# A change to a kernel

A Trainium2 kernel in raw Bass. Each change is traced through the code before it is run; then its result is given, and at the end why.

## The inputs

From the reference program:

~~~python
kernel_name = 'mk_xattn_ffn_d2_seqx_r8_1077e9'
~~~

The reference program's inputs, by name, type and shape:

~~~text
x: float32 [4, 256, 256]
ctx_2048: float32 [4, 1601, 256]
pos_BxS2: int32 [4, 1601]
itok_BxS_4096_4607: int32 [4, 256]
itok_BxS_0_1023: int32 [4, 256]
L0_xattn_Wq: float32 [2048, 256]
L0_xattn_Wk: float32 [512, 256]
L0_xattn_Wv: float32 [512, 256]
L0_xattn_Wo: float32 [256, 2048]
L0_xattn_q_norm_w: float32 [128]
L0_xattn_k_norm_w: float32 [128]
L0_ffn_gate_w: float32 [256, 32]
L0_ffn_w_gate: float32 [32, 256, 176]
L0_ffn_w_up: float32 [32, 256, 176]
L0_ffn_w_down: float32 [32, 176, 256]
L0_ffn_sw_gate: float32 [256, 352]
L0_ffn_sw_up: float32 [256, 352]
L0_ffn_sw_down: float32 [352, 256]
L1_xattn_W_kvc: float32 [256, 64]
L1_xattn_W_dq: float32 [256, 96]
L1_xattn_W_uq: float32 [96, 2048]
L1_xattn_W_qr: float32 [96, 1024]
L1_xattn_W_uk: float32 [64, 2048]
L1_xattn_W_kr: float32 [64, 64]
L1_xattn_W_uv: float32 [64, 2048]
L1_xattn_W_o: float32 [2048, 256]
L1_ffn_gate_w: float32 [256, 768]
L1_ffn_up_w: float32 [256, 768]
L1_ffn_down_w: float32 [768, 256]
L1_ffn_gate_scale: float32 [768]
L1_ffn_up_scale: float32 [768]
L1_ffn_down_scale: float32 [256]
~~~

## The kernel

This version passes the check below. Parts that the changes do not touch are left out, as marked.

~~~python
import concourse.bass as bass
from concourse import mybir
from contextlib import ExitStack
import numpy as np
F32 = mybir.dt.float32
BF16 = mybir.dt.bfloat16
I32 = mybir.dt.int32
U32 = mybir.dt.uint32
F16 = mybir.dt.float16
ALU = mybir.AluOpType
ACT = mybir.ActivationFunctionType
AX = mybir.AxisListType
P = 128
B, S, D = 4, 256, 256
TOK = B * S
TT = TOK // P
CTX = 1601
DC = D // P
KVH, REP, HD = 4, 4, 128
NK = S + CTX
# ... lines 21 to 28 left out
PI_DOWN = float(np.nextafter(np.float32(np.pi), np.float32(0)))
# ... lines 30 to 33 left out
H1, HD1, KVC, QC, R1 = 16, 128, 64, 96, 64
LOOKBACK = 8
WIN = LOOKBACK + 1
ROW = KVC + R1
CT = -(-CTX // P)
TAB_ROWS = LOOKBACK + CTX + LOOKBACK
BQ = P // H1
BLOCKS = TOK // BQ
BK = BQ * WIN
STEP_BLOCKS = 4
NEG = -1e30
SCALE1 = 1.0 / float(np.sqrt(np.float32(HD1 + R1)))
RH = R1 // 2
NSTEP = BLOCKS // STEP_BLOCKS
# ... lines 48 to 69 left out
def wait(eng, sem, value):
    if not isinstance(value, int) or value > 0:
        eng.wait_ge(sem, value)
def prepare(nc, t, x):
    with Scope(nc, "prep") as sc:
# ... lines 75 to 92 left out
        kvcT, wkr = sc.sb("kvcT", [KVC, D]), sc.sb("wkr", [KVC, R1])
# ... lines 94 to 101 left out
        mean_ps = sc.ps("mean_sum", [1, KVC])
        names = ["x_in", "small_in", "table_in", "t_out", "mean_out", "edge_out", "w_hi", "w_lo", "kv_hi", "kv_lo0", "kv_lo1", "xT_done", "xT_used",
# ... lines 104 to 108 left out
        with nc.Block() as block:
            @block.sync
            def _(sp):
# ... lines 112 to 115 left out
                for dst, src in ((wcat[:, :, 0:KVC], "kvc_l"), (kvcT[:, :], "kvcT_l"), (wkr[:, :], "wkr_l"), (cos[:, :, :], "cosk_l"), (sin[:, :, :], "sink_l")):
# ... lines 117 to 122 left out
                for b in range(B):
                    for r0 in (b * TAB_ROWS, b * TAB_ROWS + LOOKBACK + CTX):
                        sp.dma_start(t["ktab_s"][r0:r0 + LOOKBACK, :], edge[:, :]).then_inc(s["edge_out"], 16)
                for b in range(B):
# ... lines 127 to 132 left out
                    if b == 0:
                        sp.wait_ge(s["w_lo"], 1)
# ... lines 135 to 139 left out
                    sp.dma_start(t["ktab_s"][base + full:base + CTX, :], rows[0:CTX - full, b % 2, CT - 1, :]).then_inc(rows_out[b % 2], 16)
# ... lines 141 to 154 left out
            def _(pe):
# ... lines 156 to 170 left out
                for b in range(B):
# ... lines 172 to 174 left out
                    for j in range(CT):
                        q, m = divmod(j, 4)
# ... lines 177 to 185 left out
                    for j in range(CT):
                        last = nc.tensor.matmul(mean_ps[:, :], ones[:, :], rows[:, b % 2, j, 0:KVC], start=j == 0, stop=j == CT - 1)
                    last.then_inc(s["mean_done"], 1)
            @block.scalar
            def _(act):
                def weight(i):
# ... lines 192 to 194 left out
                    nc.scalar.activation(whl[i % 2][:, 0, :], w32[i % 2][:, :], ACT.Copy).then_inc(s["w_hi"], 1)
                def weight_out(i):
                    _, dst, n = WEIGHTS[i]
                    act.wait_ge(s["w_hi"], i + 1)
                    act.wait_ge(s["w_lo"], i + 1)
# ... lines 200 to 202 left out
                def high(b):
                    for n in (2 * b, 2 * b + 1):
# ... lines 205 to 208 left out
                        nc.scalar.activation(kv32[:, b % 2, :, o:o + P], xT_ps[n % 2][:, :, :], ACT.Copy).then_inc(s["xT_used"], 1)
# ... lines 210 to 212 left out
                    for c in range(DC):
                        nc.scalar.activation(kvhl[:, b % 2, 0, c, :], kv32[:, b % 2, c, :], ACT.Copy).then_inc(s["kv_hi"], 1)
                def values(b):
                    wait(act, rows_out[b % 2], 32 * (b // 2))
                    for q in range(GROUPS_K):
                        m = min(4, CT - 4 * q)
                        act.wait_ge(s["k_done"], GROUPS_K * b + q + 1)
                        nc.scalar.activation(rows[:, b % 2, 4 * q:4 * q + m, 0:KVC], ps[(GROUPS_K * b + q) % 2][:, 0:m, 0:KVC],
                                             ACT.Copy).then_inc(s["k_values"], 1)
                def mean_row(b):
                    act.wait_ge(s["mean_done"], b + 1)
                    act.wait_ge(s["filled"], 5)
                    nc.scalar.activation(mean[:, b, 0:KVC], mean_ps[:, :], ACT.Copy, scale=1.0 / CTX).then_inc(s["mean_ready"], 1)
                high(0)
                act.wait_ge(s["wkr_done"], 1)
                nc.scalar.activation(wcat[:, :, KVC:ROW], w_ps[:, :, :], ACT.Copy).then_inc(s["wcat_ready"], 1)
# ... lines 229 to 253 left out
            def _(pool):
# ... lines 255 to 262 left out
                def weight_low(i):
                    n = WEIGHTS[i][2]
                    pool.wait_ge(s["w_hi"], i + 1)
                    nc.gpsimd.tensor_tensor(whl[i % 2][:, 1, :], w32[i % 2][:, :], whl[i % 2][:, 0, :], ALU.subtract).then_inc(s["w_lo"], 1)
# ... lines 267 to 272 left out
            def _(dve):
# ... lines 274 to 286 left out
                def link(ins):
                    steps[0] += 1
                    ins.then_inc(s["angle"], 1)
                    dve.wait_ge(s["angle"], steps[0])
# ... lines 291 to 293 left out
                def rope(b):
                    for q in range(GROUPS_K):
# ... lines 296 to 300 left out
                        out = rows[:, b % 2, 4 * q:4 * q + m, KVC:ROW]
                        tile = slice(4 * q, 4 * q + m)
                        u = turned[:, g % 2, 0:m, :]
                        V.tensor_tensor(out, bank[:, 0:m, KVC:ROW], cos[:, tile, :], ALU.mult).then_inc(s["rope"], 1)
                        V.tensor_tensor(u[:, :, 0:RH], bank[:, 0:m, KVC + RH:ROW], sin[:, tile, 0:RH], ALU.mult).then_inc(s["rope"], 1)
                        V.tensor_tensor(u[:, :, RH:R1], bank[:, 0:m, KVC:KVC + RH], sin[:, tile, RH:R1], ALU.mult).then_inc(s["rope"], 1)
# ... lines 307 to 313 left out
                for b in range(B):
                    link(V.tensor_tensor(ang[:, b, :, :], pos[:, b * KT:(b + 1) * KT].unsqueeze(2).to_broadcast([P, KT, HALF]),
                                         invf[:, :].unsqueeze(1).to_broadcast([P, KT, HALF]), ALU.mult))
# ... lines 317 to 348 left out
def tasks_of(place, prep, first, last):
    found = []
    for kind, n in place:
# ... lines 352 to 354 left out
        elif kind in ("AT", "WO"):
            if not last:
                found.append((kind, n, 0))
        elif prep:
            found.append((kind, n, 1))
    return found
def projected(i, prep):
    return [x for place in SLOTS[i - 1] for x in place if x[0] in ("KV", "Q")] if i and prep else []
def attend(nc, t, x, groups=GROUPS):
    with Scope(nc, "att") as sc:
# ... lines 365 to 383 left out
        V = sc.sb("V", [P, 2, KT, 2, HD], BF16)
# ... lines 385 to 394 left out
        windows = sc.sb("windows", [P, 2, WIN * ROW])
# ... lines 396 to 399 left out
        names = ["const", "pad", "kv_done", "kvraw_ready", "vhi_ready", "k_ss", "v_lo", "q_done", "qraw_ready", "q_ss",
                 "kt_done", "kt_hi", "kt_lo", "qt_done", "qt_hi", "qt_lo", "at_done", "at_hi", "at_lo",
# ... lines 402 to 407 left out
        DONE = {"KV": "kv_done", "Q": "q_done", "KT": "kt_done", "QT": "qt_done", "AT": "at_done", "WO": "wo_done"}
# ... lines 409 to 426 left out
        with nc.Block() as block:
# ... lines 428 to 452 left out
            def _(pe):
                before = []
                def task(kind, n, ahead, g, u):
# ... lines 456 to 471 left out
                    elif kind == "Q":
# ... lines 473 to 478 left out
                    elif kind == "KT":
# ... lines 480 to 482 left out
                    elif kind == "QT":
# ... lines 484 to 486 left out
                    elif kind == "AT":
# ... lines 488 to 531 left out
                def slot(i, g, u, first, prep, last):
                    ahead, amid, behind = (tasks_of(place, prep, first, last) for place in SLOTS[i])
# ... lines 534 to 577 left out
            def rope(eng, order, kind, n, g, par, first=False):
# ... lines 579 to 587 left out
                else:
                    m, raw, weight, ss, out = REP, qraw[:, n, :, :], qw, qss[:, n, :], qp[:, n, :, :]
                    shape = [P, m, HALF]
                    cos, sin = (tab[:, par, a, n:n + 1, :].to_broadcast(shape) for a in range(2))
                    eng.wait_ge(s["qraw_ready"], nth("Q", n, g))
                a, b, c = scaled[:, 0:m, :], cosd[:, 0:m, :], sind[:, 0:m, :]
                eng.tensor_tensor(a, raw[:, 0:m, :], weight[:, :].unsqueeze(1).to_broadcast([P, m, HD]), ALU.mult).then_inc(linked, 1)
                step(1)
                eng.tensor_tensor(b.rearrange("p m (e f) -> p m e f", e=2), a.rearrange("p m (e f) -> p m e f", e=2),
                                  cos.unsqueeze(2).to_broadcast([P, m, 2, HALF]), ALU.mult).then_inc(linked, 1)
# ... lines 598 to 613 left out
                if kind == "KV":
                    wait(eng, s["kt_done"], nth("KT", n // 2, g - 1))
                else:
                    wait(eng, s["qt_done"], nth("QT", n, g - 1))
                eng.tensor_tensor(out, b, scale.unsqueeze(2).to_broadcast([P, m, HD]), ALU.mult)\
                    .then_inc(s["kp_done" if kind == "KV" else "qp_done"], 1)
            @block.scalar
            def _(act):
                def task(kind, n, ahead, g, u):
# ... lines 623 to 627 left out
                    if kind == "KV":
# ... lines 629 to 632 left out
                        nc.scalar.activation(kvraw[:, n % 4, 0:m, :], bank[:, 0:m, :], ACT.Copy).then_inc(s["kvraw_ready"], 1)
                    elif kind == "Q":
                        wait(act, s["qp_done"], nth("Q", n, gt - 1))
                        nc.scalar.activation(qraw[:, n, :, :].rearrange("p h d -> p (h d)"), aux[:, :], ACT.Copy).then_inc(s["qraw_ready"], 1)
                    else:
                        hi, _ = halves(kind, n, gt, par)
                        nc.scalar.activation(hi, aux[:, 0:hi.shape[-1]], ACT.Copy).then_inc(s[kind.lower() + "_hi"], 1)
                def values_high(kind, n, gt, par):
                    if kind == "KV":
# ... lines 642 to 645 left out
                        nc.scalar.activation(V[:, par, 2 * n:2 * n + m, 0, :], kvraw[:, n % 4, 0:m, HD:2 * HD], ACT.Copy).then_inc(s["vhi_ready"], 1)
                def probs_high(tile, i, j):
                    act.wait_ge(s["pt_done"], NB * tile + j + 1)
                    m = quad(j)
                    nc.scalar.activation(pT[:, i % 2, 0, 4 * j:4 * j + m, :], pT_ps[j % 2][:, 0:m, :], ACT.Copy).then_inc(s["pt_hi"], 1)
# ... lines 651 to 656 left out
                def output(tile, i):
                    act.wait_ge(s["pv_done"], tile + 1)
                    act.wait_ge(s["rinv_ready"], tile + 1)
                    nc.scalar.activation(attn[:, i, :], out_ps[:, i % 2, :], ACT.Copy, scale=rinv[:, i % 4:i % 4 + 1]).then_inc(s["o_done"], 1)
                def slot(i, g, u, first, prep, last):
                    ahead, amid, behind = (tasks_of(place, prep, first, last) for place in SLOTS[i])
# ... lines 663 to 695 left out
            def _(dve):
# ... lines 697 to 710 left out
                def raw_rows(kind, n, gt, par):
# ... lines 712 to 722 left out
                    elif kind == "Q":
# ... lines 724 to 728 left out
                def row_max(tile, i):
                    for k, (lo, n) in enumerate(BANKS):
                        dve.wait_ge(s["qk_done"], NB * tile + k + 1)
                        nc.vector.reduce_max(mx[:, i % 2, k:k + 1], scores[:, lo:lo + n], AX.X).then_inc(s["bank_max"], 1)
                    dve.wait_ge(s["bank_max"], NB * tile + NB)
                    nc.vector.tensor_reduce(negmax[:, i % 4:i % 4 + 1], mx[:, i % 2, :], AX.X, ALU.max, negate=True).then_inc(s["negmax_ready"], 1)
                def row_sum(tile, i):
                    dve.wait_ge(s["exp_done"], NB * tile + NB)
                    nc.vector.reduce_sum(rsum[:, i % 4:i % 4 + 1], es[:, i % 4, :], AX.X).then_inc(s["sum_ready"], 1)
# ... lines 738 to 744 left out
                def slot(i, g, u, first, prep, last):
                    ahead, amid, behind = (tasks_of(place, prep, first, last) for place in SLOTS[i])
# ... lines 747 to 768 left out
                nc.vector.tensor_scalar(segt[:, :], segt[:, :], 0.0, float(CTX - 1 + LOOKBACK), ALU.max, ALU.min).then_inc(s["row_ready"], 1)
                dve.wait_ge(s["row_ready"], 2)
                for b in range(B):
                    tiles = slice(b * TT // B, (b + 1) * TT // B)
                    nc.vector.tensor_scalar(first_row[:, tiles], segt[:, tiles], float(b * TAB_ROWS), None, ALU.add).then_inc(s["row_ready"], 1)
# ... lines 774 to 782 left out
            def _(pool):
# ... lines 784 to 807 left out
                def store(n):
                    pool.wait_ge(gathered[n % 2], 16 * (n // 2 + 1))
                    pool.dma_start(t["near_s"][n * P * WIN:(n + 1) * P * WIN, :].rearrange("(p j) c -> p (j c)", j=WIN), windows[:, n % 2, :]).then_inc(stored[n % 2], 16)
# ... lines 811 to 836 left out
for _name, _width in (("tri", P), ("before", E_ALL), ("upto", E_ALL), ("lane", P), ("slot", NSLOT), ("tokm", TT), ("spare", NSLOT), ("zero", D)):
    CONST[_name] = slice(sum(c.stop - c.start for c in CONST.values()), sum(c.stop - c.start for c in CONST.values()) + _width)
NCONST = CONST["zero"].stop
NCAST = CONST["upto"].stop
SPAN = 512
STEPS = TOK // SPAN
def normalize(nc, t, name, x, hhl, h32=None, loads=(), rows=None):
    with Scope(nc, name) as sc:
# ... lines 845 to 849 left out
        with nc.Block() as block:
# ... lines 851 to 875 left out
            def _(act):
                for n in range(TT):
                    act.wait_ge(s["t_done"], n + 1)
                    if h32 is not None:
                        nc.scalar.activation(h32[:, :, n * P:(n + 1) * P], ps[n % 4][:, :, :], ACT.Copy).then_inc(s["t_lo"], 1)
                        continue
                    nc.scalar.activation(hhl[:, 0, :, n * P:(n + 1) * P], ps[n % 4][:, :, :], ACT.Copy).then_inc(s["t_hi"], 1)
# ... lines 883 to 898 left out
def route(nc, t, x, h32, sel, selb, gates, wabs, wvo, loads):
    with Scope(nc, "route") as sc:
        gw = sc.sb("gw", [P, DC, E_ALL])
        logit, sig = (sc.sb(n, [P, TT, E_ALL]) for n in ("logit", "sig"))
        strict, same, pa, pb = (sc.sb(n, [P, TT, E_ALL]) for n in ("strict", "same", "pa", "pb"))
# ... lines 904 to 907 left out
        uqT, ukT, uvT, wo1 = (sc.sb(n, [P, H1, w]) for n, w in (("uqT", QC), ("ukT", KVC), ("uvT", KVC), ("wo1", D)))
# ... lines 909 to 914 left out
        with nc.Block() as block:
            @block.tensor
            def _(pe):
# ... lines 918 to 923 left out
                for i in range(2):
                    for m in range(8):
                        h = 8 * i + m
                        last = nc.tensor.matmul(a_ps[i][0:QC, m * KVC:(m + 1) * KVC], uqT[:, h, :], ukT[:, h, :], start=True, stop=True)
                    last.then_inc(s["a_done"], 1)
                for h in range(H1):
                    wait(pe, s["a_used"], h - 1)
                    last = nc.tensor.matmul(a_ps[(h + 2) % 4][0:KVC, 0:D], uvT[:, h, :], wo1[:, h, :], start=True, stop=True)
                    last.then_inc(s["a_done"], 1)
            @block.scalar
            def _(act):
                act.wait_ge(s["step"], 1)
                nc.scalar.activation(sig[:, :, :], logit[:, :, :], ACT.Sigmoid).then_inc(s["sig_ready"], 1)
                for i in range(2):
                    act.wait_ge(s["a_done"], i + 1)
                    nc.scalar.activation(wabs[:, 8 * i:8 * i + 8, :], a_ps[i][0:QC, :].rearrange("p (m k) -> p m k", m=8), ACT.Copy).then_inc(s["a_used"], 1)
                for h in range(H1):
                    act.wait_ge(s["a_done"], h + 3)
                    nc.scalar.activation(wvo[KVC * (h % 2):KVC * (h % 2) + KVC, h // 2, :], a_ps[(h + 2) % 4][0:KVC, 0:D], ACT.Copy).then_inc(s["a_used"], 1)
            @block.vector
            def _(dve):
                steps = [0]
                V = nc.vector
                def link(ins):
                    steps[0] += 1
                    ins.then_inc(s["step"], 1)
                    dve.wait_ge(s["step"], steps[0])
                def wide(ap, n):
                    return ap.to_broadcast([P, TT, n])
                def choose(vals, n, k, width, out):
# ... lines 954 to 956 left out
                    link(V.tensor_tensor(st, v, wide(best[:, :, k - 1:k], n), ALU.is_gt))
                    link(V.tensor_tensor(eq, v, wide(best[:, :, k - 1:k], n), ALU.is_equal))
                    link(V.reduce_sum(few[:, :], st, AX.X))
                    link(V.tensor_scalar(few[:, :], few[:, :], -1.0, float(k), ALU.mult, ALU.add))
# ... lines 961 to 967 left out
                    link(V.tensor_tensor(a, a, wide(few[:, :].unsqueeze(2), n), ALU.is_le))
# ... lines 969 to 973 left out
                link(V.tensor_reduce(gmax[:, :, 0:GRP], logit[:, :, :].rearrange("p t (g e) -> p t g e", g=GRP), AX.X, ALU.max))
                choose(gmax, GRP, TOP_GRP, 8, gsel[:, :, :])
                dve.wait_ge(s["sig_ready"], 1)
                spread = gsel[:, :, :].unsqueeze(3).to_broadcast([P, TT, GRP, EPG])
# ... lines 978 to 984 left out
                link(V.reduce_sum(few[:, :], pa[:, :, :], AX.X))
                link(V.reciprocal(few[:, :], few[:, :]))
                link(V.tensor_tensor(gates[:, :, :], pa[:, :, :], wide(few[:, :].unsqueeze(2), E_ALL), ALU.mult))
def experts(nc, t, x, wabs, wvo, wq):
    with Scope(nc, "moe") as sc:
# ... lines 990 to 1038 left out
        with nc.Block() as block:
# ... lines 1040 to 1082 left out
            def _(pe):
                def rank_and_count():
# ... lines 1085 to 1095 left out
                    nc.tensor.matmul(base_ps, tiles_of[:, :], cast[0:E_ALL, CONST["before"]], start=True, stop=True)
                    nc.tensor.matmul(last_ps, cast[0:E_ALL, CONST["upto"]], tiles_of[:, 0:E_ALL], start=True, stop=True).then_inc(s["base_done"], 1)
# ... lines 1098 to 1156 left out
            def _(act):
# ... lines 1158 to 1161 left out
                def rows_turned(i):
                    act.wait_ge(s["xt_done"], i + 1)
                    wait(act, s["up_done"], SHARED + i - 2)
                    nc.scalar.activation(xT[:, i % 3, :, :], xt_ps[i % 2][:, 0:DC * P].rearrange("p (c n) -> p c n", c=DC), ACT.Copy).then_inc(s["xt_sb"], 1)
                def result(i):
                    act.wait_ge(s["y_done"], SHARED + i + 1)
                    wait(act, stored[i % YRING], 16 * (i // YRING))
                    nc.scalar.activation(ysb[:, i % YRING, :], y_ps[i % 2][:, 0:D], ACT.Copy).then_inc(s["y_sb"], 1)
# ... lines 1170 to 1177 left out
            def _(dve):
                V = nc.vector
                steps = [0]
                def link(ins):
                    steps[0] += 1
                    ins.then_inc(s["index"], 1)
                    dve.wait_ge(s["index"], steps[0])
                def wide(ap):
                    return ap.to_broadcast([P, TT, E_ALL])
                def tiles_and_slots():
# ... lines 1188 to 1197 left out
                    link(V.scalar_tensor_tensor(v[:, :, :], rank_ps, -1.0, wide(base[:, :].unsqueeze(1)), ALU.mult, ALU.add))
# ... lines 1199 to 1205 left out
                    link(V.scalar_tensor_tensor(lane_no[:, :, :], tile_no[:, :, :], -float(P), slot[:, :, :], ALU.mult, ALU.add))
                    dve.wait_ge(s["expert_done"], 1)
                    V.tensor_scalar(expert_of[:, :], expert_ps[0:1, :], float(E_ALL - 1), None, ALU.min).then_inc(s["expert_ready"], 1)
                def hot(n):
                    wait(dve, s["table_part"], n - 1)
                    for k in range(TOPK):
                        V.tensor_scalar(lane_hot[:, n % 2, k, :], const[:, CONST["lane"]], lane_no[:, n, k:k + 1], None, ALU.is_equal)
                        tok = CONST["tokm"].start + n
                        V.tensor_scalar(tile_hot[:, n % 2, k, 0, :], const[:, CONST["slot"]], tile_no[:, n, k:k + 1], const[:, tok:tok + 1], ALU.is_equal, ALU.mult)
                        last = V.tensor_scalar(tile_hot[:, n % 2, k, 1, :], const[:, CONST["slot"]], tile_no[:, n, k:k + 1], float(k - TOPK), ALU.is_equal, ALU.mult)
                    last.then_inc(s["hot"], 1)
                def token_table():
                    dve.wait_ge(s["table_part"], TT)
                    V.tensor_scalar(token_row[:, :], token_ps[:, 0:NSLOT], float(EMPTY), None, ALU.add).then_inc(s["table_ready"], 1)
                    link(V.tensor_scalar(turn_no[:, :], token_ps[:, NSLOT:2 * NSLOT], float(TOK), float(UNUSED), ALU.mult, ALU.add))
                    link(V.scalar_tensor_tensor(spare[:, :], turn_no[:, :], float(UNUSED), const[:, CONST["spare"]], ALU.is_equal, ALU.mult))
                    link(V.tensor_tensor(turn_no[:, :], turn_no[:, :], spare[:, :], ALU.add))
                    link(V.tensor_scalar(spare[:, :], token_ps[:, 0:NSLOT], 0.0, float(EMPTY), ALU.is_lt, ALU.mult))
# ... lines 1224 to 1239 left out
                def shares(k):
# ... lines 1241 to 1244 left out
                    then(V.tensor_tensor(hit[:, :, :], v[:, :, :], wide(first8[:, :, k:k + 1]), ALU.is_equal), 1)
                    then(V.tensor_tensor(hit[:, :, :], hit[:, :, :], gates[:, :, :], ALU.mult), 2)
                    then(V.reduce_sum(share[:, :, k], hit[:, :, :], AX.X), 3)
                def quantize(n):
# ... lines 1249 to 1251 left out
                        ins.then_inc(s["quant"], 1)
                        dve.wait_ge(s["quant"], done + k)
                    then(V.tensor_scalar(magic[:, :].bitcast(I32), w.bitcast(I32), 0x7F800000, None, ALU.bitwise_and), 1)
                    then(V.tensor_scalar(magic[:, :], magic[:, :], 2.0 ** -6, 1.5 * 2 ** 20, ALU.max, ALU.mult), 2)
                    then(V.tensor_tensor(y8[:, :], w, magic[:, :], ALU.add), 3)
                    then(V.tensor_tensor(y8[:, :], y8[:, :], magic[:, :], ALU.subtract), 4)
                    then(V.tensor_scalar(over[:, :], y8[:, :], E4M3_MAX, 3e38, ALU.is_gt, ALU.mult), 5)
                    then(V.tensor_scalar(magic[:, :], y8[:, :], -E4M3_MAX, 3e38, ALU.is_lt, ALU.mult), 6)
                    then(V.tensor_tensor(over[:, :], over[:, :], magic[:, :], ALU.add), 7)
                    then(V.tensor_scalar(over[:, :], over[:, :], 10.0, None, ALU.mult), 8)
                    then(V.scalar_tensor_tensor(y8[:, :], y8[:, :], 1.0, over[:, :], ALU.mult, ALU.add), 9)
                    then(V.tensor_tensor(wq_flat[:, part], y8[:, :], over[:, :], ALU.subtract), QUANT_STEPS)
                def add_row(q):
                    n, k = divmod(q, TOPK)
                    if k == 0:
                        dve.wait_ge(back[n % 2], 16 * (n // 2 + 1))
                    dve.wait_ge(s["added"], SHARED + q)
                    V.scalar_tensor_tensor(x[:, n, :], y6[:, n % 2, k, :], share[:, n, k:k + 1], x[:, n, :], ALU.mult, ALU.add).then_inc(s["added"], 1)
                tiles_and_slots()
                part = 0
                for j in range(JOBS + 2):
                    if j < TT:
                        hot(j)
                    if j < JOBS:
                        hidden(j)
                    if 0 <= j - 2 < SHARED:
                        add_shared(j - 2)
                    if 0 <= j - 1 < JOBS:
                        hidden_turned(j - 1)
                    if j == TT:
                        token_table()
                    if SHARED + 4 <= j < SHARED + 4 + TOPK:
                        shares(j - SHARED - 4)
                    if j >= SHARED + 12 and j % 2 == 0 and part < PARTS:
                        if part == 0:
                            dve.wait_ge(s["w8_in"], 16)
                        quantize(part)
                        part += 1
                assert part == PARTS
                dve.wait_ge(s["share_step"], 3 * TOPK)
                for q in range(TT * TOPK):
                    add_row(q)
def window_attention(nc, t, x, hhl, wabs, wvo):
    with Scope(nc, "win") as sc:
        HB = 2
        DEPTH = 10
        wdq32, wdq = sc.sb("wdq32", [P, DC, QC]), sc.sb("wdq", [P, 2, DC, QC], BF16)
        wqr32, wqt32 = sc.sb("wqr32", [QC, H1, R1]), sc.sb("wqt32", [QC, H1, R1])
        parts = [sc.sb(f"parts{i}", [QC, 2, H1, R1], BF16) for i in range(3)]
        cosq, sinq = sc.sb("cosq", [P, S]), sc.sb("sinq", [P, S])
        qc = sc.sb("qc", [QC, 2, TOK], BF16)
        qT = sc.sb("qT", [P, TOK, H1])
        cq, sq = sc.sb("cq", [P, 2, SPAN]), sc.sb("sq", [P, 2, SPAN])
        ident = sc.sb("ident", [P, P])
        own = sc.sb("own", [P, BK])
        own1 = sc.sb("own1", [P, BK])
        seg_i, seg = sc.sb("seg_i", [P, BLOCKS], I32), sc.sb("seg", [P, BLOCKS])
        place = sc.sb("place", [P, WIN])
        key = sc.sb("key", [P, BLOCKS, WIN])
        bad = sc.sb("bad", [P, BLOCKS, WIN])
        none = sc.sb("none", [P, BLOCKS])
        keep = sc.sb("keep", [P, BLOCKS])
        near = sc.sb("near", [BK + 1, DEPTH, STEP_BLOCKS, ROW])
        keyT = sc.sb("keyT", [P, 2, STEP_BLOCKS, BK])
        picked = sc.sb("picked", [P, 2, STEP_BLOCKS, BK])
        sc9 = sc.sb("sc9", [P, 3, STEP_BLOCKS, WIN])
        top = sc.sb("top", [P, 2, STEP_BLOCKS])
# ... lines 1319 to 1329 stand in the diff
        b8 = [sc.ps(f"b{i}", [P, 512]) for i in range(8)]
        with nc.Block() as block:
            @block.sync
            def _(sp):
                for n in range(NSTEP):
                    wait(sp, s["o_done"], n - DEPTH + 1)
                    rows = t["near_s"][n * STEP_BLOCKS * BK:(n + 1) * STEP_BLOCKS * BK, :]
                    sp.dma_start(near[0:BK, n % DEPTH, :, :], rows.rearrange("(m p) c -> p m c", m=STEP_BLOCKS)).then_inc(near_in[n % DEPTH], 16)
                    b = n * B // NSTEP
                    sp.dma_start(near[BK:BK + 1, n % DEPTH, :, :], t["mean_s"][b:b + 1, :].unsqueeze(1).to_broadcast([1, STEP_BLOCKS, ROW])).then_inc(near_in[n % DEPTH], 16)
            @block.tensor
            def _(pe):
                pe.wait_ge(s["in_"], 160)
                pe.wait_ge(s["w_lo"], 1)
                for f in range(HB):
                    for c in range(DC):
                        for a, w in ((0, 0), (0, 1), (1, 0)):
# ... lines 1347 to 1362 stand in the diff
                        for a, w in ((0, 0), (0, 1), (1, 0)):
# ... lines 1364 to 1371 stand in the diff
                    for m in range(STEP_BLOCKS):
                        last = nc.tensor.transpose(b8[n % 2][:, m * BK:(m + 1) * BK], near[0:BK, n % DEPTH, m, :], ident[0:BK, 0:BK])
# ... lines 1374 to 1381 stand in the diff
                        last = nc.tensor.matmul(b8[2 + n % 2][:, m * BK:(m + 1) * BK], qT[:, t0:t0 + BQ, :].rearrange("p t h -> p (t h)"),
                                                keyT[:, n % 2, m, :], start=True, stop=True)
                    last.then_inc(s["sc_done"], 1)
                def turn(n):
                    pe.wait_ge(s["pr_ready"], n + 1)
                    pe.wait_ge(s["pr_mean"], n + 1)
                    wait(pe, s["pt_ready"], n - 1)
                    for m in range(STEP_BLOCKS):
                        last = nc.tensor.transpose(b8[4 + n % 2][0:BK + 1, m * P:(m + 1) * P], pr[:, n % 3, m, :], ident[:, :])
                    last.then_inc(s["pt_done"], 1)
                def value(n):
                    pe.wait_ge(s["pt_ready"], n + 1)
                    wait(pe, s["o_used"], 2 * n)
                    for m in range(STEP_BLOCKS):
                        last = nc.tensor.matmul(b8[6][0:KVC, m * P:(m + 1) * P], near[:, n % DEPTH, m, 0:KVC], prT[:, n % 2, m, :], start=True, stop=True)
                    last.then_inc(s["o_done"], 1)
                def project(n):
                    pe.wait_ge(s["o_used"], 2 * TSTEP * (n + 1))
                    wait(pe, s["added"], n)
                    for hp in range(H1 // 2):
                        last = nc.tensor.matmul(b8[7][:, 0:D], ol[:, n % 2, hp, :], wvo[:, hp, :], start=hp == 0, stop=hp == H1 // 2 - 1)
                    last.then_inc(s["y_done"], 1)
                keys(0)
                keys(1)
                for n in range(NSTEP + 5):
                    if n < NSTEP:
                        score(n)
                    if 3 <= n < NSTEP + 3:
                        turn(n - 3)
                    if n + 2 < NSTEP:
                        keys(n + 2)
                    if 4 <= n < NSTEP + 4:
                        value(n - 4)
                    if 5 <= n and (n - 4) % TSTEP == 0:
                        project((n - 4) // TSTEP - 1)
            @block.scalar
            def _(act):
                act.wait_ge(s["in_"], 160)
                nc.scalar.activation(wdq[:, 0, :, :], wdq32[:, :, :], ACT.Copy).then_inc(s["w_hi"], 1)
                for i, w in enumerate((wabs, wqr32, wqt32)):
                    nc.scalar.activation(parts[i][:, 0, :, :], w[:, :, :], ACT.Copy).then_inc(s["parts_hi"], 1)
# ... lines 1423 to 1433 stand in the diff
                    nc.scalar.activation(keyT[:, n % 2, :, :].rearrange("p m k -> p (m k)"), b8[n % 2][:, 0:STEP_BLOCKS * BK], ACT.Copy).then_inc(s["kt_ready"], 1)
                def exps(n):
                    act.wait_ge(s["rest"], 3 * n + 3)
                    nc.scalar.activation(sc9[:, n % 3, :, :], sc9[:, n % 3, :, :], ACT.Exp).then_inc(s["e_ready"], 1)
                def copy_weights(n):
                    act.wait_ge(s["pt_done"], n + 1)
                    wait(act, s["o_done"], n - 1)
                    nc.scalar.activation(prT[:, n % 2, :, :].rearrange("p m k -> p (m k)"), b8[4 + n % 2][0:BK + 1, :], ACT.Copy).then_inc(s["pt_ready"], 1)
                def copy_out(n):
                    act.wait_ge(s["o_done"], n + 1)
                    tile, t0 = n // TSTEP, n % TSTEP * STEP_BLOCKS * BQ
                    if n % TSTEP == 0:
                        wait(act, s["y_done"], tile - 1)
                    src = b8[6][0:KVC, :].rearrange("p (t g e) -> p e g t", g=H1 // 2, e=2)
                    for e in range(2):
                        nc.scalar.activation(ol[KVC * e:KVC * e + KVC, tile % 2, :, t0:t0 + STEP_BLOCKS * BQ], src[:, e, :, :], ACT.Copy).then_inc(s["o_used"], 1)
                copy_keys(0)
                copy_keys(1)
                for n in range(NSTEP + 4):
                    if 3 <= n < NSTEP + 3:
                        copy_weights(n - 3)
                    if n + 2 < NSTEP:
                        copy_keys(n + 2)
                    if 4 <= n:
                        copy_out(n - 4)
                    if n < NSTEP:
                        exps(n)
            @block.gpsimd
            def _(pool):
                pool.wait_ge(s["in_"], 160)
# ... lines 1464 to 1475 stand in the diff
                    nc.gpsimd.tensor_tensor(pr[:, n % 3, :, 0:BK].rearrange("p m (q j) -> p m q j", j=WIN),
                                            own1[:, :].rearrange("p (q j) -> p q j", j=WIN).unsqueeze(1).to_broadcast([P, STEP_BLOCKS, BQ, WIN]),
                                            sc9[:, n % 3, :, :].unsqueeze(2).to_broadcast([P, STEP_BLOCKS, BQ, WIN]), ALU.mult).then_inc(s["pr_ready"], 1)
            @block.vector
            def _(dve):
                V = nc.vector
                dve.wait_ge(s["in_"], 160)
                dve.wait_ge(s["w_hi"], 1)
                V.tensor_tensor(wdq[:, 1, :, :], wdq32[:, :, :], wdq[:, 0, :, :], ALU.subtract).then_inc(s["w_lo"], 1)
                dve.wait_ge(s["parts_hi"], 1)
                V.tensor_tensor(parts[0][:, 1, :, :], wabs[:, :, :], parts[0][:, 0, :, :], ALU.subtract).then_inc(s["parts_lo0"], 1)
                for f in range(HB):
                    dve.wait_ge(s["qc_hi"], f + 1)
                    cols = slice(f * SPAN, (f + 1) * SPAN)
                    V.tensor_tensor(qc[:, 1, cols], b8[f][0:QC, :], qc[:, 0, cols], ALU.subtract).then_inc(s["qc_lo"], 1)
                steps = [0]
                def link(ins):
# ... lines 1493 to 1513 stand in the diff
                    V.tensor_tensor(picked[:, n % 2, :, :], b8[2 + n % 2][:, 0:STEP_BLOCKS * BK].rearrange("p (m k) -> p m k", m=STEP_BLOCKS),
                                    own[:, :].unsqueeze(1).to_broadcast([P, STEP_BLOCKS, BK]), ALU.mult).then_inc(s["picked_"], 1)
                    dve.wait_ge(s["picked_"], n + 1)
                    blocks = slice(STEP_BLOCKS * n, STEP_BLOCKS * n + STEP_BLOCKS)
                    w = sc9[:, n % 3, :, :]
                    link(V.reduce_sum(w, picked[:, n % 2, :, :].rearrange("p m (q j) -> p m j q", j=WIN), AX.X))
                    V.tensor_tensor(w, w, bad[:, blocks, :], ALU.add).then_inc(s["rest"], 1)
                    dve.wait_ge(s["rest"], 3 * n + 1)
                    V.tensor_reduce(top[:, n % 2, :], w, AX.X, ALU.max).then_inc(s["rest"], 1)
                    dve.wait_ge(s["rest"], 3 * n + 2)
                    V.tensor_tensor(w, w, top[:, n % 2, :].unsqueeze(2).to_broadcast([P, STEP_BLOCKS, WIN]), ALU.subtract).then_inc(s["rest"], 1)
                def weigh(n):
                    blocks = slice(STEP_BLOCKS * n, STEP_BLOCKS * n + STEP_BLOCKS)
                    w = sc9[:, n % 3, :, :]
                    total = top[:, n % 2, :]
                    dve.wait_ge(s["e_ready"], n + 1)
                    link(V.reduce_sum(total, w, AX.X))
                    link(V.reciprocal(total, total))
                    link(V.tensor_tensor(total, total, keep[:, blocks], ALU.mult))
                    V.tensor_tensor(w, w, total.unsqueeze(2).to_broadcast([P, STEP_BLOCKS, WIN]), ALU.mult).then_inc(s["w_ready"], 1)
                    wait(dve, s["pt_done"], n - 2)
                    V.tensor_copy(pr[:, n % 3, :, BK:BK + 1], none[:, blocks].unsqueeze(2)).then_inc(s["pr_mean"], 1)
                for n in range(NSTEP + 5):
                    if n < NSTEP:
                        pick(n)
                    if 1 <= n < NSTEP + 1:
                        weigh(n - 1)
                    if 5 <= n and (n - 4) % TSTEP == 0:
                        tile = (n - 4) // TSTEP - 1
                        dve.wait_ge(s["y_done"], tile + 1)
                        V.tensor_tensor(x[:, tile, :], b8[7][:, 0:D], x[:, tile, :], ALU.add).then_inc(s["added"], 1)
def feed_forward(nc, t, x, hhl, wq):
    with Scope(nc, "ffn") as sc:
        scales, dscale = sc.sb("scales", [P, 2, FC]), sc.sb("dscale", [P, D])
        silu, h = sc.sb("silu", [P, 2, SPAN]), sc.sb("h", [P, 2, SPAN])
        hs = sc.sb("hs", [P, 2, FC, TOK], BF16)
        y = sc.sb("y", [P, 2, D])
        gate_w, up_w = (wq[:, k, :].rearrange("p (c n) -> p c n", c=DC) for k in (0, 1))
        down_w = wq[:, 2, :].rearrange("p (c n) -> p c n", c=FC)
        s = {n: sc.sem(n) for n in ["in_", "up_done", "silu_done", "h_done", "h_hi", "h_lo", "y_done", "scaled", "added", "out_"]}
        normalize(nc, t, "norm4", x, hhl, None, [(scales[:, :, :], t["scales_l"], s["in_"]), (dscale[:, :], t["dscale_l"], s["in_"])])
        up_ps = [sc.ps(f"up{i}", [P, SPAN]) for i in range(4)]
        y_ps = [sc.ps(f"y{i}", [P, D]) for i in range(2)]
        with nc.Block() as block:
            @block.sync
            def _(sp):
                for n in range(TT):
                    sp.wait_ge(s["added"], n + 1)
                    sp.dma_start(t["out_l"][n], x[:, n, :]).then_inc(s["out_"], 16)
                sp.wait_ge(s["out_"], 16 * TT)
            @block.tensor
            def _(pe):
                for f in range(STEPS):
                    for k in range(FC):
                        q = FC * f + k
                        wait(pe, s["h_done"], q - 1)
                        for g, w in enumerate((gate_w, up_w)):
                            for c in range(DC):
                                for a in range(2):
                                    last = nc.tensor.matmul(up_ps[2 * (q % 2) + g][:, :], w[:, c, k * P:(k + 1) * P], hhl[:, a, c, f * SPAN:(f + 1) * SPAN],
                                                            start=(c, a) == (0, 0), stop=(c, a) == (DC - 1, 1))
                            last.then_inc(s["up_done"], 1)
                for n in range(TT):
                    pe.wait_ge(s["h_lo"], FC * (n * P // SPAN + 1))
                    wait(pe, s["scaled"], n - 1)
                    for k in range(FC):
# ... lines 1580 to 1584 left out
            def _(act):
                act.wait_ge(s["in_"], 32)
                for f in range(STEPS):
                    for k in range(FC + 1):
# ... lines 1589 to 1593 left out
                        if k:
                            act.wait_ge(s["h_done"], q)
                            nc.scalar.activation(hs[:, 0, k - 1, f * SPAN:(f + 1) * SPAN], h[:, (q - 1) % 2, :], ACT.Copy).then_inc(s["h_hi"], 1)
            @block.vector
            def _(dve):
                dve.wait_ge(s["in_"], 32)
                for f in range(STEPS):
                    for k in range(FC + 1):
# ... lines 1602 to 1608 left out
                        if k:
                            dve.wait_ge(s["h_hi"], q)
                            cols = slice(f * SPAN, (f + 1) * SPAN)
# ... lines 1612 to 1618 left out
def program(nc, t):
# ... lines 1620 to 1630 left out
    scratch("near_s", [TOK * WIN, ROW], F32)
    with Scope(nc, "all") as top:
# ... lines 1633 to 1635 left out
        with Scope(nc, "rest") as rest:
            hhl = rest.sb("hhl", [P, 2, DC, TOK], BF16)
            wq = rest.sb("wq", [P, 3, DC * FI], BF16)
            wabs, wvo = rest.sb("wabs", [QC, H1, KVC]), rest.sb("wvo", [P, H1 // 2, D])
# ... lines 1640 to 1642 left out
def layout(i):
# ... lines 1644 to 1646 left out
    ctx[..., :CTX] = np.asarray(i["ctx_2048"]).transpose(0, 2, 1).reshape(B, DC, P, CTX).transpose(0, 2, 1, 3)
# ... lines 1648 to 1670 left out
    wqr = np.asarray(i["L1_xattn_W_qr"]).reshape(QC, H1, R1)
    seg_ids = np.asarray(i["itok_BxS_0_1023"]).reshape(BLOCKS, BQ)
    seg_rows = np.ascontiguousarray(np.repeat(seg_ids, H1, 1).T.astype(np.int32))
    place = np.broadcast_to(np.arange(WIN, dtype=np.float32) - LOOKBACK, (P, WIN)).copy()
    own = np.repeat(np.repeat(np.eye(BQ, dtype=np.float32), H1, 0), WIN, 1)
# ... lines 1676 to 1680 left out
    table[:E_ALL, CONST["upto"]] = np.triu(np.ones((E_ALL, E_ALL), np.float32))
# ... lines 1682 to 1685 left out
    return {
# ... lines 1687 to 1698 left out
        "uqT_l": np.ascontiguousarray(np.asarray(i["L1_xattn_W_uq"]).reshape(QC, H1, HD1).transpose(2, 1, 0)),
        "ukT_l": np.ascontiguousarray(np.asarray(i["L1_xattn_W_uk"]).reshape(KVC, H1, HD1).transpose(2, 1, 0)),
        "uvT_l": np.ascontiguousarray(np.asarray(i["L1_xattn_W_uv"]).reshape(KVC, H1, HD1).transpose(2, 1, 0)),
        "wo1_l": np.ascontiguousarray(np.asarray(i["L1_xattn_W_o"]).reshape(H1, HD1, D).transpose(1, 0, 2)),
        "wdq_l": chunks(i["L1_xattn_W_dq"]),
        "wqr_l": wqr, "wqt_l": np.ascontiguousarray(np.concatenate([wqr[..., RH:], wqr[..., :RH]], -1)),
        "segt_l": np.ascontiguousarray(seg_ids.reshape(TT, P).T.astype(np.int32)), "segq_l": seg_rows, "place_l": place, "own_l": own * np.float32(SCALE1), "own1_l": own,
# ... lines 1706 to 1725 left out
~~~

## The check

Each version is built for the chip and then run in the instruction-level simulator with its race detector on. The run must end, and the outputs must be finite and agree with the reference within bounds. A version can fail by a data race, a semaphore race, a deadlock, NaN or inf, wrong values, a read of memory that it has not written, or a refusal by the build. The simulator fills memory that was never written with NaN and refuses most reads of bytes that still belong to an earlier tile.

## Change 1, to the kernel above

~~~diff
--- before.py
+++ after.py
@@ -1319,11 +1319,17 @@
         pr = sc.sb("pr", [P, 3, STEP_BLOCKS, BK + 1])
         prT = sc.sb("prT", [BK + 1, 2, STEP_BLOCKS, P])
         ol = sc.sb("ol", [P, 2, H1 // 2, P])
-        names = ["in_", "w_hi", "w_lo", "qc_done", "qc_hi", "qc_lo", "parts_hi", "parts_lo0", "parts_lo", "r_done", "cs_ready", "n_copied", "r_ready", "mask", "kt_done", "kt_ready",
+        names = ["in_", "w_hi", "w_lo", "qc_done", "qc_hi", "qc_lo", "parts_hi", "parts_lo0", "parts_lo", "r_done", "cs_ready", "n_copied", "r_ready", "r_vector", "mask", "kt_done", "kt_ready",
                  "sc_done", "picked_", "rest", "e_ready", "w_ready", "pr_mean", "pr_ready", "pt_done", "pt_ready", "o_done", "o_used", "y_done", "added"]
         s = {n: sc.sem(n) for n in names}
         near_in = [sc.sem(f"near_in{i}") for i in range(DEPTH)]
         TSTEP = P // (BQ * STEP_BLOCKS)
+        PAIR_HEADS = H1 // 2
+        JOBS_Q = PAIR_HEADS * HB
+        def vector_adds(q, par):
+            return par == 1 and q % 3 == 1
+        def added_on(vector, upto):
+            return sum(vector_adds(q, par) == vector for q in range(upto) for par in range(2))
         normalize(nc, t, "norm3", x, hhl, None, [(dst, t[src], s["in_"]) for dst, src in (
             (wdq32[:, :, :], "wdq_l"), (wqr32[:, :, :], "wqr_l"), (wqt32[:, :, :], "wqt_l"), (cosq[:, :], "cosq_l"), (sinq[:, :], "sinq_l"),
             (ident[:, :], "ident_l"), (own[:, :], "own_l"), (own1[:, :], "own1_l"), (seg_i[:, :], "segq_l"), (place[:, :], "place_l"))])
@@ -1347,16 +1353,15 @@
                             last = nc.tensor.matmul(b8[f][0:QC, :], wdq[:, w, c, :], hhl[:, a, c, f * SPAN:(f + 1) * SPAN],
                                                     start=(c, a, w) == (0, 0, 0), stop=(c, a) == (DC - 1, 1))
                     last.then_inc(s["qc_done"], 1)
-                for q in range(H1 // 2 * HB):
-                    hp, f = divmod(q, HB)
+                for q in range(JOBS_Q):
+                    f, hp = divmod(q, PAIR_HEADS)
                     pe.wait_ge(s["qc_lo"], HB)
                     pe.wait_ge(s["parts_lo0"], 1)
-                    for par in range(2):
-                        wait(pe, s["n_copied"], 2 * (q - 1) + par + 1)
-                        for a, w in ((0, 0), (0, 1), (1, 0)):
-                            last = nc.tensor.matmul(b8[par][0:KVC, :], parts[0][:, w, 2 * hp + par, :], qc[:, a, f * SPAN:(f + 1) * SPAN],
-                                                    start=(a, w) == (0, 0), stop=a == 1)
-                        last.then_inc(s["r_done"], 1)
+                    wait(pe, s["n_copied"], 2 * (q - 1))
+                    for a, w in ((0, 0), (0, 1), (1, 0)):
+                        last = nc.tensor.matmul(b8[q % 2][:, :], parts[0][:, w, 2 * hp:2 * hp + 2, :].rearrange("p h r -> p (h r)"),
+                                                qc[:, a, f * SPAN:(f + 1) * SPAN], start=(a, w) == (0, 0), stop=a == 1)
+                    last.then_inc(s["r_done"], 1)
                     wait(pe, s["cs_ready"], 2 * (q - 1))
                     pe.wait_ge(s["parts_lo"], 2)
                     for k in range(2):
@@ -1364,8 +1369,8 @@
                             last = nc.tensor.matmul(b8[2 + 2 * (q % 2) + k][:, :], parts[1 + k][:, w, 2 * hp:2 * hp + 2, :].rearrange("p h r -> p (h r)"),
                                                     qc[:, a, f * SPAN:(f + 1) * SPAN], start=(a, w) == (0, 0), stop=a == 1)
                     last.then_inc(s["r_done"], 1)
-                pe.wait_ge(s["n_copied"], 2 * HB * (H1 // 2))
-                pe.wait_ge(s["cs_ready"], 2 * HB * (H1 // 2))
+                pe.wait_ge(s["n_copied"], 2 * JOBS_Q)
+                pe.wait_ge(s["cs_ready"], 2 * JOBS_Q)
                 def keys(n):
                     pe.wait_ge(near_in[n % DEPTH], 32 * (n // DEPTH + 1))
                     wait(pe, s["kt_ready"], n - 1)
@@ -1374,8 +1379,10 @@
                     last.then_inc(s["kt_done"], 1)
                 def score(n):
                     pe.wait_ge(s["kt_ready"], n + 1)
-                    if n == 0:
-                        pe.wait_ge(s["r_ready"], H1 * HB)
+                    if n in (0, NSTEP // 2):
+                        upto = PAIR_HEADS if n == 0 else JOBS_Q
+                        pe.wait_ge(s["r_ready"], added_on(False, upto))
+                        pe.wait_ge(s["r_vector"], added_on(True, upto))
                     wait(pe, s["picked_"], n - 1)
                     for m in range(STEP_BLOCKS):
                         t0 = (STEP_BLOCKS * n + m) * BQ
@@ -1423,11 +1430,11 @@
                 for f in range(HB):
                     act.wait_ge(s["qc_done"], f + 1)
                     nc.scalar.activation(qc[:, 0, f * SPAN:(f + 1) * SPAN], b8[f][0:QC, :], ACT.Copy).then_inc(s["qc_hi"], 1)
-                for q in range(H1 // 2 * HB):
-                    hp, f = divmod(q, HB)
+                for q in range(JOBS_Q):
+                    f, hp = divmod(q, PAIR_HEADS)
+                    act.wait_ge(s["r_done"], 2 * q + 1)
                     for par in range(2):
-                        act.wait_ge(s["r_done"], 3 * q + par + 1)
-                        nc.scalar.activation(qT[0:KVC, f * SPAN:(f + 1) * SPAN, 2 * hp + par], b8[par][0:KVC, :], ACT.Copy).then_inc(s["n_copied"], 1)
+                        nc.scalar.activation(qT[0:KVC, f * SPAN:(f + 1) * SPAN, 2 * hp + par], b8[q % 2][KVC * par:KVC * par + KVC, :], ACT.Copy).then_inc(s["n_copied"], 1)
                 def copy_keys(n):
                     act.wait_ge(s["kt_done"], n + 1)
                     wait(act, s["sc_done"], n - 1)
@@ -1464,12 +1471,15 @@
                 for i, w in ((1, wqr32), (2, wqt32)):
                     pool.wait_ge(s["parts_hi"], i + 1)
                     nc.gpsimd.tensor_tensor(parts[i][:, 1, :, :], w[:, :, :], parts[i][:, 0, :, :], ALU.subtract).then_inc(s["parts_lo"], 1)
-                for q in range(H1 // 2 * HB):
-                    hp, f = divmod(q, HB)
+                for q in range(JOBS_Q):
+                    f, hp = divmod(q, PAIR_HEADS)
                     pool.wait_ge(s["cs_ready"], 2 * q + 2)
                     for par in range(2):
+                        if vector_adds(q, par):
+                            continue
                         rows = slice(R1 * par, R1 * par + R1)
                         nc.gpsimd.tensor_tensor(qT[KVC:P, f * SPAN:(f + 1) * SPAN, 2 * hp + par], cq[rows, q % 2, :], sq[rows, q % 2, :], ALU.add).then_inc(s["r_ready"], 1)
+                pool.wait_ge(s["r_ready"], added_on(False, JOBS_Q))
                 for n in range(NSTEP):
                     pool.wait_ge(s["w_ready"], n + 1)
                     wait(pool, s["pt_done"], n - 2)
@@ -1493,21 +1503,37 @@
                     steps[0] += 1
                     ins.then_inc(s["mask"], 1)
                     dve.wait_ge(s["mask"], steps[0])
-                for q in range(H1 // 2 * HB):
-                    dve.wait_ge(s["r_done"], 3 * q + 3)
-                    wait(dve, s["r_ready"], 2 * (q - 1))
+                wide = [P, BLOCKS, WIN]
+                def mask(k):
+                    if k == 0:
+                        link(V.tensor_copy(seg[:, :], seg_i[:, :]))
+                    elif k == 1:
+                        link(V.tensor_tensor(key[:, :, :], seg[:, :].unsqueeze(2).to_broadcast(wide), place[:, :].unsqueeze(1).to_broadcast(wide), ALU.add))
+                    elif k == 2:
+                        link(V.tensor_scalar(bad[:, :, :], key[:, :, :], 0.0, NEG, ALU.is_lt, ALU.mult))
+                    elif k == 3:
+                        link(V.tensor_scalar(key[:, :, :], key[:, :, :], float(CTX - 1), NEG, ALU.is_gt, ALU.mult))
+                    elif k == 4:
+                        link(V.tensor_tensor(bad[:, :, :], bad[:, :, :], key[:, :, :], ALU.add))
+                    elif k == 5:
+                        link(V.tensor_reduce(none[:, :], bad[:, :, :], AX.X, ALU.max))
+                    elif k == 6:
+                        link(V.tensor_scalar(none[:, :], none[:, :], NEG, None, ALU.is_equal))
+                    elif k == 7:
+                        link(V.tensor_scalar(keep[:, :], none[:, :], -1.0, 1.0, ALU.mult, ALU.add))
+                for q in range(JOBS_Q):
+                    f, hp = divmod(q, PAIR_HEADS)
+                    dve.wait_ge(s["r_done"], 2 * q + 2)
+                    wait(dve, s["r_ready"], added_on(False, q - 1))
+                    wait(dve, s["r_vector"], added_on(True, q - 1))
                     for k, (out, tab) in enumerate(((cq, cosq), (sq, sinq))):
                         V.tensor_tensor(out[:, q % 2, :].rearrange("p (b t) -> p b t", t=S), b8[2 + 2 * (q % 2) + k][:, :].rearrange("p (b t) -> p b t", t=S),
                                         tab[:, :].unsqueeze(1).to_broadcast([P, SPAN // S, S]), ALU.mult).then_inc(s["cs_ready"], 1)
-                wide = [P, BLOCKS, WIN]
-                link(V.tensor_copy(seg[:, :], seg_i[:, :]))
-                link(V.tensor_tensor(key[:, :, :], seg[:, :].unsqueeze(2).to_broadcast(wide), place[:, :].unsqueeze(1).to_broadcast(wide), ALU.add))
-                link(V.tensor_scalar(bad[:, :, :], key[:, :, :], 0.0, NEG, ALU.is_lt, ALU.mult))
-                link(V.tensor_scalar(key[:, :, :], key[:, :, :], float(CTX - 1), NEG, ALU.is_gt, ALU.mult))
-                link(V.tensor_tensor(bad[:, :, :], bad[:, :, :], key[:, :, :], ALU.add))
-                link(V.tensor_reduce(none[:, :], bad[:, :, :], AX.X, ALU.max))
-                link(V.tensor_scalar(none[:, :], none[:, :], NEG, None, ALU.is_equal))
-                link(V.tensor_scalar(keep[:, :], none[:, :], -1.0, 1.0, ALU.mult, ALU.add))
+                    if q % 2 == 0:
+                        mask(q // 2)
+                    if vector_adds(q, 1):
+                        dve.wait_ge(s["cs_ready"], 2 * q + 2)
+                        V.tensor_tensor(qT[KVC:P, f * SPAN:(f + 1) * SPAN, 2 * hp + 1], cq[KVC:P, q % 2, :], sq[KVC:P, q % 2, :], ALU.add).then_inc(s["r_vector"], 1)
                 def pick(n):
                     dve.wait_ge(s["sc_done"], n + 1)
                     wait(dve, s["pr_ready"], n - 2)
~~~

### Trace

1. The diff, hunk by hunk.
 - Names: adds semaphore `r_vector`; adds `PAIR_HEADS` = 8, `JOBS_Q` = 16, `vector_adds`, `added_on`.
 - PE job loop: order becomes f-major; one 128-row matmul group into `b8[q % 2]` replaces two 64-row groups; `n_copied` wait is now `2 * (q - 1)`; `r_done` rises twice a job.
 - `score`: waits on `r_ready` and `r_vector` at n = 0 and n = 16.
 - ScalarE: one wait a job, then two copies from halves of `b8[q % 2]` into `qT[0:64]`.
 - GpSimd: skips some adds; one wait on `r_ready` after the loop.
 - VectorE: mask steps spread over the jobs; new waits; some adds into `qT[64:128]`.

2. Constants. TOK = 1024, BQ = 8, BLOCKS = 128, NSTEP = 32, HB = 2, SPAN = 512. `vector_adds` is true for par 1 and q = 1, 4, 7, 10, 13. So `added_on(True, 8)` = 3, `added_on(False, 8)` = 13, `added_on(True, 16)` = 5 and `added_on(False, 16)` = 27. A sum of bools is an int, and `range(-1)` is empty, so `wait` skips the zeros for the first jobs. The two counts match GpSimd's 32 - 5 adds and VectorE's 5.

3. Job order. `f, hp = divmod(q, PAIR_HEADS)` stands on every engine that uses f or hp: PE, ScalarE, GpSimd and VectorE. Jobs 0 to 7 cover tokens 0 to 511, and jobs 8 to 15 cover 512 to 1023. All 16 (f, hp) pairs occur once.

4. The merged matmul. `parts[0][:, w, 2 * hp:2 * hp + 2, :]` is [96, 2, 64] with adjacent heads, so `"p h r -> p (h r)"` merges into 128 columns. Output rows 0 to 63 are head 2hp and rows 64 to 127 are head 2hp + 1. The output is 128 × 512 fp32, exactly one bank. `start` is on (0,0), `stop` on (1,0), one open group in that bank. This is sound.

5. Can a matmul overwrite a bank still being read? Job 0 takes `b8[0]` and job 1 `b8[1]`, which held the `qc` sums; `pe.wait_ge(s["qc_lo"], HB)` follows VectorE's reads, and each of those waited for ScalarE's `qc_hi`. Job 2 waits `n_copied >= 2`, both copies of job 0. Job 9 waits 16, the copies of jobs 0 to 7, and its bank was last used by job 7. Job 15 waits 28, through job 13. `n_copied` is raised by ScalarE only, in order. The bank alternation is covered.

6. `r_done` counts. The first group makes it 2q + 1, the second 2q + 2. ScalarE waits `2 * q + 1`, VectorE `2 * q + 2`; at q = 15 these are 31 and 32, the final value. The Trainium skill's TensorE page states that matmuls start and complete in program order, so the value names the group. The cosine and sine banks 2 to 5 wait `cs_ready >= 2 * (q - 1)`, as the two VectorE products a job require.

7. Is the ScalarE copy legal? It reads `b8[q % 2][64:128]` and writes `qT[0:64]` for par 1. Starts are 64 and 0, both quadrant starts. `copy_out` moves the other way, from `b8[6][0:KVC]` to `ol` at KVC, so a start shift on this engine builds. PE meanwhile writes the other bank or banks 2 to 5. No bank is shared.

8. `cq` and `sq` halves. VectorE rewrites half q % 2 after `r_ready >= added_on(False, q - 1)` and `r_vector >= added_on(True, q - 1)`. For q = 3 these are 3 and 1: jobs 0 and 1 fully consumed. For q = 15: jobs 0 to 13, so 28 - 5 = 23 and 5. The half's last readers, both GpSimd and VectorE, belong to job q - 2 and are included. Each semaphore has a single incrementing engine, so other increments cannot meet the wait.

9. VectorE's own add. It reads `cq` and `sq` just written on the same engine. The Trainium skill's VectorE page warns that its pipeline flush does not make a same-engine read-after-write safe; `dve.wait_ge(s["cs_ready"], 2 * q + 2)` demands both products of this job, so the data has landed. All operands are SBUF and start at partition 64, so the different-quadrant hang does not arise.

10. Does this add race with GpSimd? In job 1 GpSimd writes `qT[64:128, 0:512, 2]` while VectorE writes `qT[64:128, 0:512, 3]`. The elements interleave at a stride of 16 fp32 but never coincide. The passing code already has such an unordered interleave: after `w_ready`, GpSimd writes `pr[..., 0:BK]` while VectorE writes `pr[..., BK:BK + 1]`, across the same m stride. An exact element comparison therefore applies, and there is no conflict. ScalarE's half lies in partitions 0 to 63.

11. Score against late adds. PE leaves the job loop after `n_copied >= 32` and `cs_ready >= 32`, so banks 0 to 5 are free and every ScalarE half of `qT` is written. `score(0)` then waits `r_ready >= 13`, `r_vector >= 3`: jobs 0 to 7. Steps 0 to 15 read tokens up to (4·15 + 3)·8 + 7 = 511, all f = 0. GpSimd may still write tokens 512 and above, in separate bytes per partition. `score(16)` starts at token 512 and waits 27 and 5, all adds. The split is exact.

12. Mask steps. `if q % 2 == 0: mask(q // 2)` runs k = 0 to 7 at q = 0 to 14, all eight once and in the old order. Each goes through `link`, which increments `mask` and waits. `wide` is defined before the loop; `seg_i` and `place` arrived under `in_ >= 160`. `bad`, `none` and `keep` are complete before `pick(0)`. The `steps` counter simply runs on in later `link` calls.

13. Deadlock? GpSimd needs only `cs_ready` for job q; VectorE at q needs job q - 2's adds; PE at q needs job q - 2's products and copies. Every edge points backwards or to an earlier stage of the same job. GpSimd's closing `r_ready >= 27` is met by its own adds before the `pr` loop, which waits on `w_ready`; the `r_ready >= 27` of `score(16)` needs only those adds, which do not depend on the attention steps. There is no cycle. One further semaphore is a small growth.

14. Weighing. No fault follows from the steps. The riskiest new access is PE reading `qT` at n = 0 to 15 while GpSimd's adds of jobs 14 and 15 may still run; the f-major order and the second wait at `n in (0, NSTEP // 2)` close it. Next is VectorE's add beside GpSimd's, closed by disjoint heads. The version is forecast to pass.

Verdict before the run: it passes the check (chance of passing: 91 in 100).

### Result

The version passed the check. It also gave the right result on a Trainium2 chip.

## Why change 1 passed

A near version failed with a data race:

~~~text
RaceCondition: Serialization hazard (Pool instruction with Q7 core 0 reading SBUF partitions 64-79 then Pool instruction with Q7 core 4 reading SBUF partitions 64-79): the earlier instruction is Pool instruction #1603 and engine Pool is only synchronized with Pool instructions through #1599 when the current instruction issues; two Q7 cores both reading, or both writing, the same 16 SBUF partitions at the same time can corrupt data and hang the Pool engine (seen on trn2 hardware). Make the Pool engine wait for the earlier instruction's completion before it issues the current one.
Earlier instruction:
[cut]
~~~

From that version to this one:

~~~diff
--- before.py
+++ after.py
@@ -1480,4 +1480,5 @@
                         rows = slice(R1 * par, R1 * par + R1)
                         nc.gpsimd.tensor_tensor(qT[KVC:P, f * SPAN:(f + 1) * SPAN, 2 * hp + par], cq[rows, q % 2, :], sq[rows, q % 2, :], ALU.add).then_inc(s["r_ready"], 1)
+                pool.wait_ge(s["r_ready"], added_on(False, JOBS_Q))
                 for n in range(NSTEP):
                     pool.wait_ge(s["w_ready"], n + 1)
~~~

The easiest place to break is GpSimd's passage from the `qT` adds to the `pr` multiply. A par 1 add reads `cq[rows, q % 2, :]` from partition 64, so core 0 covers 64-79. The multiply reads `own1[:, :]` and `sc9` from partition 0, so core 4 covers 64-79. The rule comes from the message: the second instruction needs a wait for the first's completion.

Before the change, `pe.wait_ge(s["r_ready"], H1 * HB)` held `score(0)` for all 32 adds, and the chain through `pick`, `weigh` and `w_ready` carried that to GpSimd. Now `score(0)` asks for only 13. VectorE's last job waits for `added_on(False, 14)` = 23, so `w_ready` vouches for 23 of 27 adds. The four left are jobs 14 and 15, two each.

The message's gap from #1599 to #1603 is also four. The earlier instruction is therefore likely job 15's par 1 add, and the later one likely the first `pr` multiply. The only differing line, `pool.wait_ge(s["r_ready"], added_on(False, JOBS_Q))`, waits for all 27 and removes the hazard.

The trace in hindsight. The forecast was right. Steps 2, 8 and 11 settled the job counts, buffer reuse and token split. The gap is in step 13, which tested GpSimd's closing wait only for deadlock: "met by its own adds before the `pr` loop". It did not ask what the wait orders, so the start-64 adds followed by a start-0 multiply went unexamined, and step 14 ranked the `qT` read as the riskiest access instead. The pass settles for the checker the interleaved adds of step 10, which rested on a comparison with the `pr` writes, and the partition-shifted copy of step 7. The chip run gave the right result as well.

To carry over. When a change relaxes a wait that also ordered a Pool instruction behind earlier Pool work, compare the operands' start partitions and check that Pool still waits for the earlier completions before different Q7 cores touch the same 16 partitions.
